# A change to a kernel

A Trainium2 kernel in raw Bass. Each change is traced through the code before it is run; then its result is given, and at the end why.

## The inputs

From the reference program:

~~~python
kernel_name = 'mk_prb_d2_jaxref_r8_0c3c84'
~~~

The reference program's inputs, by name, type and shape:

~~~text
L0_attn_x: float32 [8, 512, 128]
L0_attn_Q: float32 [64, 128, 16]
L0_attn_K: float32 [64, 128, 16]
L0_attn_V: float32 [64, 128, 16]
L0_attn_W: float32 [128, 64, 16]
L0_ffn_router_weight: float32 [32, 128]
L0_ffn_e_score_bias: float32 [32]
L0_ffn_gate_up_proj: float32 [32, 128, 128]
L0_ffn_down_proj: float32 [32, 128, 64]
L0_ffn_shared_gate_w: float32 [128, 128]
L0_ffn_shared_up_w: float32 [128, 128]
L0_ffn_shared_down_w: float32 [128, 128]
L1_attn_norm_w: float32 [128]
L1_attn_Wq: float32 [128, 128]
L1_attn_Wk: float32 [128, 64]
L1_attn_Wv: float32 [128, 64]
L1_attn_Wo: float32 [128, 128]
L1_attn_gate: float32 []
L1_attn_log_temperature: float32 []
L1_ffn_qweights: int32 [6, 128, 128]
L1_ffn_scales: float32 [6, 128, 8]
L1_ffn_biases: float32 [6, 128]
L1_ffn_lora_a: float32 [6, 32, 128]
L1_ffn_lora_b: float32 [6, 128, 32]
L1_ffn_ln_gamma: float32 [3, 128]
L1_ffn_ln_beta: float32 [3, 128]
~~~

## The kernel

This version passes the check below. Parts that the changes do not touch are left out, as marked.

~~~python
from contextlib import ExitStack
import concourse.bass as bass
from concourse import mybir
F32 = mybir.dt.float32
F32R = mybir.dt.float32r
BF16 = mybir.dt.bfloat16
I32 = mybir.dt.int32
U32 = mybir.dt.uint32
ACT = mybir.ActivationFunctionType
ALU = mybir.AluOpType
AX = mybir.AxisListType.X
P = 128
B, T, D = 8, 512, 128
TILES = T // P
H0, DQ = 16, 64
PAIRS = H0 // 2
E, I, TOPK = 32, 64, 6
UNITS = 1 + E // 2
H1, KV1, HD1 = 4, 2, 32
QKV1 = (H1 + 2 * KV1) * HD1
R, GROUP, NLIN = 32, 16, 6
BLOCKS = NLIN // 2
# ... lines 23 to 25 left out
NORM_MIN = 1e-12
NEG = -1e30
GONE = -3e38
TAKEN = 3e38
SCALE0 = (DQ / D) / DQ
OUT0 = 1.0 / H0
G = 4
ROUNDS0 = B * PAIRS
TT = B * TILES
LNS = 1 + BLOCKS
# ... lines 36 to 41 stand in the diff
def split_matmul(nc, out, lhs, rhs, start, stop, **kw):
    (lh, ll), (rh, rl) = lhs, rhs
    nc.tensor.matmul(out, lh, rh, start=start, stop=False, **kw)
    nc.tensor.matmul(out, lh, rl, start=False, stop=False, **kw)
    return nc.tensor.matmul(out, ll, rh, start=False, stop=stop, **kw)
class Chain:
    def __init__(self, eng, sem, base):
        self.eng, self.sem, self.base, self.n = eng, sem, base, 0
    def step(self, ins):
        ins.then_inc(self.sem, 1)
        self.n += 1
        self.eng.wait_ge(self.sem, self.base + self.n)
        return self
def build(nc, a, out_dram):
    with ExitStack() as ctx:
        def sb(name, shape, dt=F32):
            return ctx.enter_context(nc.sbuf_tensor(name, shape, dt))
        def sem(name):
            return ctx.enter_context(nc.semaphore(name))
        x_all = sb("x_all", [P, B, TILES, D])
        wraw = sb("wraw", [P, UNITS, 2 * P])
        wqkv_raw = wraw[:, 0:12, :].rearrange("p u n -> p (u n)")
        wqkv_hi = sb("wqkv_hi", [P, 3, PAIRS, P], F32R)
        wqkv_lo = sb("wqkv_lo", [P, 3, PAIRS, P], F32R)
        gu_hi = sb("gu_hi", [P, UNITS, 2 * P], F32R)
        gu_lo = sb("gu_lo", [P, UNITS, 2 * P], F32R)
        down = sb("down", [P, UNITS, D])
        w_out0 = sb("w_out0", [P, PAIRS, D])
        rw_raw = sb("rw_raw", [P, E])
        ebias = sb("ebias", [P, E])
        wqkv1 = sb("wqkv1", [P, QKV1])
        norm_w = sb("norm_w", [P, 1])
        wo1 = sb("wo1", [P, D])
        gate1 = sb("gate1", [P, 1])
        temp1 = sb("temp1", [P, 2])
        lin = sb("lin", [P, NLIN, D])
        la = sb("la", [R, NLIN, D])
        lb = sb("lb", [R, NLIN, D])
        bias_col = sb("bias_col", [P, NLIN])
        bias_row = sb("bias_row", [1, NLIN, D])
# ... lines 82 to 88 left out
        mhalf = sb("mhalf", [P, TT])
        stats = sb("stats", [P, TT, 6])
        mv = sb("mv", [P, TT, 2])
        var = sb("var", [P, TT])
        rstd = sb("rstd", [P, TT])
        xn = sb("xn", [P, TILES, D])
        xt_hi = sb("xt_hi", [P, T], F32R)
# ... lines 96 to 103 stand in the diff
        mneg = sb("mneg", [P, 2, TILES])
        rsum = sb("rsum", [P, 2, TILES])
        rinv = sb("rinv", [P, 2, TILES])
        probs = sb("probs", [P, 2 * HALF])
        pt = sb("pt", [P, 2, TILES, TILES, P])
        yt = sb("yt", [P, PAIRS, T])
        comb3 = sb("comb3", [P, TT, P], BF16)
        combt = sb("combt", [P, T], BF16)
        gst_hi = sb("gst_hi", [P, 2, 2 * P], F32R)
        gst_lo = sb("gst_lo", [P, 2, 2 * P], F32R)
        rsmall = sb("rsmall", [P, 2, TT])
        top8 = sb("top8", [P, TT, 8])
        mv_b = mv[:, :, :].rearrange("p (b t) s -> p b t s", t=TILES)
        rstd_b = rstd[:, :].rearrange("p (b t) -> p b t", t=TILES)
        comb3_b = comb3[:, :, :].rearrange("p (b t) e -> p b t e", t=TILES)
        flat_pt = pt[:, :, :, :, :].rearrange("p h j t q -> p (h j t q)")
        flat_yt = yt[:, :, :].rearrange("p n t -> p (n t)")
        qw = probs[:, 0:NLIN * D].rearrange("p (n d) -> p n d", n=NLIN).bitcast(I32)
        qs = probs[:, HALF:HALF + NLIN * D].rearrange("p (n d) -> p n d", n=NLIN)
        logits, rl, rexp, comb = (flat_yt[:, n * TT * E:(n + 1) * TT * E].rearrange("p (t e) -> p t e", e=E) for n in range(4))
        logits_b = logits.rearrange("p (b t) e -> p b t e", t=TILES)
        xn_setup = [flat_pt[:, s * T:(s + 1) * T].rearrange("p (t d) -> p t d", t=TILES) for s in range(2)]
# ... lines 126 to 131 stand in the diff
                flat_yt, wraw[:, :, :].rearrange("p u n -> p (u n)")]
        def rows(v):
            return v.rearrange("p (t n) -> p t n", t=TILES)
        xn1 = [rows(room[g][:, 0:T]) for g in range(G)]
        ht = [room[g][:, T:2 * T] for g in range(G)]
        gt = [room[g][:, 2 * T:3 * T] for g in range(G)]
        zn = [rows(room[g][:, 3 * T:4 * T]) for g in range(G)]
        qkv1 = [rows(room[g][:, 4 * T:6 * T]) for g in range(G)]
        kn1 = [rows(room[g][:, 6 * T:7 * T]) for g in range(G)]
        y1t = [room[g][:, 7 * T:8 * T] for g in range(G)]
        QK = (H1 + KV1) * HD1
        sq1 = [rows(room[g][:, 2 * T:2 * T + TILES * QK]) for g in range(G)]
        ss1 = sb("ss1", [P, G, TILES * (H1 + KV1)])
        rn1 = sb("rn1", [P, G, TILES * (H1 + KV1)])
        psum = ctx.enter_context(nc.psum_tensor("psum", [P, 8, 512], F32))
        bank = [psum[:, i, :] for i in range(8)]
        score_bank = bank[0:3]
        turn_bank = bank[3:5]
        Q0, Q1, Y = bank[5], bank[6], bank[7]
        ACC = Y
        UNIT_BANKS = [bank[0:3], [bank[3], bank[4], bank[6]]]
        x_loaded = sem("x_loaded")
        qkvw_loaded = sem("qkvw_loaded")
        guw_loaded = sem("guw_loaded")
        w_loaded = sem("w_loaded")
        const_ready = sem("const_ready")
        pool_setup = sem("pool_setup")
# ... lines 159 to 167 stand in the diff
        row_ready = sem("row_ready")
        tr_done = sem("tr_done")
        xt_hi_ready = sem("xt_hi_ready")
        xt_lo_ready = sem("xt_lo_ready")
        logits_done = sem("logits_done")
        rl_ready = sem("rl_ready")
        rexp_done = sem("rexp_done")
        comb_ready = sem("comb_ready")
# ... lines 176 to 186 stand in the diff
        exp_done = sem("exp_done")
        rinv_ready = sem("rinv_ready")
        normed = sem("normed")
        turned = sem("turned")
# ... lines 191 to 223 left out
        def wait_alone(eng, s, value):
            eng.wait_ge(s, value)
            eng.sem_inc(waits_over, 1)
# ... lines 227 to 231 left out
        def _(sp):
# ... lines 233 to 235 left out
            sp.dma_start(wqkv_raw, a["wqkv"]).then_inc(qkvw_loaded, 16)
            sp.wait_ge(lo_setup, 1)
            sp.dma_start(wraw[:, :, :], a["gu"]).then_inc(guw_loaded, 16)
            with sp.Fori(0, B) as b:
                dst = out_v[b, :, :, :]
                src = x_all[:, b, :, :]
                sp.wait_ge(rows_ready, b + (B + 1))
                sp.dma_start(dst, src).then_inc(stored, 16)
            sp.wait_ge(stored, 16 * B)
# ... lines 245 to 254 left out
        W_LOADS = 16 * len(small_loads)
        @block.gpsimd
        def _(pool):
            setup = Chain(pool, pool_setup, 0)
# ... lines 259 to 266 left out
            pool.memset(comb3[:, :, 3 * E:3 * E + 1], 1.0).then_inc(pool_setup, 1)
# ... lines 268 to 279 left out
            pool.memset(corr[:, :, E:E + 2], GONE).then_inc(const_ready, 1)
            pool.wait_ge(const_ready, 1)
            pool.wait_ge(var_ready, 1)
            for b in range(B):
                s = slice(b * TILES, (b + 1) * TILES)
                pool.tensor_tensor(rstd[:, s], var[:, s], mhalf[:, s], ALU.pow).then_inc(rstd_ready, 1)
            def stage_qk(n, p):
                pool.tensor_copy(wst_hi[:, :, :], wqkv_hi[:, 0:2, p, :]).then_inc(wst_ready, 1)
                pool.tensor_copy(wst_lo[:, :, :], wqkv_lo[:, 0:2, p, :]).then_inc(wst_ready, 1)
            def divide_by_sums(rnd):
                for c in range(NCH):
                    pool.wait_ge(rinv_ready, rnd * NCH + c + 1)
                    for h, t, _ in CHUNKS[c]:
                        w = P * (t + 1)
                        v = probs[:, h * HALF + PROB[t]:h * HALF + PROB[t] + w]
                        last = pool.tensor_tensor(v, v, rinv[:, h, SLOT[t]:SLOT[t] + 1].to_broadcast([P, w]), ALU.mult)
                    last.then_inc(normed, 1)
            def stage_gu(n, u, s):
                pool.tensor_copy(gst_hi[:, s, :], gu_hi[:, u, :]).then_inc(gst_ready, 1)
                pool.tensor_copy(gst_lo[:, s, :], gu_lo[:, u, :]).then_inc(gst_ready, 1)
            def stage_first(b):
                stage_qk(b * PAIRS, 0)
                wait_alone(pool, qk_done, (b * PAIRS + 1) * 2)
                stage_qk(b * PAIRS + 1, 1)
            def first_layer(b):
                with pool.Fori(0, PAIRS - 2) as p:
                    divide_by_sums(b * PAIRS + p)
                    wait_alone(pool, qk_done, (b * PAIRS + p) * 2 + 4)
                    stage_qk(b * PAIRS + p + 2, p + 2)
                for s in range(2):
                    divide_by_sums(b * PAIRS + PAIRS - 2 + s)
                    stage_gu(b * UNITS + s, s, s)
                wait_alone(pool, gu_done, b * UNITS + 1)
                stage_gu(b * UNITS + 2, 2, 0)
                with pool.Fori(0, (UNITS - 3) // 2) as i:
# ... lines 315 to 323 stand in the diff
            first_layer(B - 1)
            with pool.Fori(0, GROUPS) as q:
                n0 = q * G
                def inv_sqrt(n, g):
                    pool.wait_ge(var_ready, q * LNS * G + n + 2)
                    s = slice(g * TILES, (g + 1) * TILES)
                    pool.tensor_tensor(rstd[:, s], var[:, s], mhalf[:, s], ALU.pow).then_inc(rstd_ready, 1)
                for g in range(G):
                    inv_sqrt(g, g)
                for g in range(G):
                    s = slice(g * TILES, (g + 1) * TILES)
                    pool.wait_ge(ms_ready, n0 + g + 1)
                    pool.tensor_tensor(rsmall[:, 0, s], rsmall[:, 1, s], mhalf[:, s], ALU.pow).then_inc(rms_ready, 1)
                for i in range(STEPS):
# ... lines 338 to 341 left out
                    elif i < 2 * G:
                        g = i - G
                        wait_alone(pool, tr_done, n0 + (2 * B + g + 1))
                        pool.tensor_tensor(xn1[g], xn1[g], x_all[:, n0 + g, :, :], ALU.add).then_inc(xr_ready, 1)
# ... lines 346 to 348 left out
        def _(act):
            for dst, src in small_loads:
                act.dma_start(dst, src).then_inc(w_loaded, 16)
            act.wait_ge(qkvw_loaded, 16)
            act.activation(wqkv_hi[:, :, :, :].rearrange("p a b n -> p (a b n)"), wqkv_raw, ACT.Copy).then_inc(hi_setup, 1)
            with act.Fori(0, B // 2) as i:
# ... lines 355 to 375 stand in the diff
                    for h, t, o in CHUNKS[c]:
                        w = P * (t + 1)
                        s = slice(SLOT[t], SLOT[t] + 1)
                        last = act.activation(probs[:, h * HALF + PROB[t]:h * HALF + PROB[t] + w], score_bank[c % 3][:, o:o + w],
                                              ACT.Exp, bias=mneg[:, h, s], accum_out=rsum[:, h, s])
# ... lines 381 to 392 stand in the diff
                act.wait_ge(qk_done, n * 2 + 2)
                act.activation(qk_hi[:, 1, :], Q1, ACT.Copy).then_inc(qk_hi_ready, 1)
            def copy_y(n, dst):
                act.wait_ge(y_done, n + 1)
                act.activation(dst, Y, ACT.Copy).then_inc(y_ready, 1)
            def silu(n, s, wait_buffer):
                act.wait_ge(gu_done, n + 1)
                if wait_buffer:
                    act.wait_ge(hm_ready, n - 1)
# ... lines 402 to 425 stand in the diff
                silu(b * UNITS + 1, 1, False)
                silu(b * UNITS + 2, 0, True)
                with act.Fori(0, (UNITS - 3) // 2) as i:
                    for s in range(2):
                        silu(b * UNITS + i * 2 + (s + 3), (s + 1) % 2, True)
# ... lines 431 to 439 stand in the diff
            take_rows(B - 1)
            with act.Fori(0, GROUPS) as q:
                n0 = q * G
                for g in range(G):
                    act.wait_ge(row_ready, n0 + 2 * B + g + 1)
                    for t in range(TILES):
                        last = act.activation(gt[g][:, t * P:(t + 1) * P], xn1[g][:, t, :], ACT.Square,
                                              accum_out=rsmall[:, 0, g * TILES + t:g * TILES + t + 1])
                    last.then_inc(ssq_ready, 1)
                    act.wait_ge(tr_done, n0 + 2 * B + g + 1)
                    act.activation(ht[g], bank[g], ACT.Copy).then_inc(ht_ready, 1)
                for g in range(G):
                    act.wait_ge(qkv1_done, n0 + g + 1)
                    s = 4 + 2 * (g % 2)
                    act.activation(qkv1[g].rearrange("p t n -> p (t n)"), psum[:, s:s + 2, :].rearrange("p b n -> p (b n)"),
                                   ACT.Copy).then_inc(qkv1_ready, 1)
                def take_ffn(g):
                    act.wait_ge(ffn_done, n0 + g + 1)
                    act.activation(xn1[g].rearrange("p t d -> p (t d)"), bank[g], ACT.Copy).then_inc(ffn_ready, 1)
                for i in range(STEPS):
                    k, g = i // G, i % G
                    act.wait_ge(znt_done, n0 * BLOCKS + i + 1)
                    act.activation(gt[g], bank[4 + g], ACT.Gelu, scale=ln_g[:, k:k + 1], bias=ln_b[:, k:k + 1]).then_inc(gt_ready, 1)
# ... lines 463 to 467 left out
                split_qk(n0 + ROUNDS0, 1.0)
                for r in range(2 * G):
                    exps(n0 * 2 + ROUNDS0 + r, (lambda: take_rows1((r - 3) // 2)) if r % 2 == 1 and r > 1 else None)
                    if r % 2 == 1 and r < 2 * G - 1:
                        split_qk(n0 + ROUNDS0 + (r + 1) // 2, 1.0)
# ... lines 473 to 476 left out
        GROUP_LINKS = (2 * LNS + 4) * G
        @block.vector
        def _(dve):
            chain = Chain(dve, dve_chain, 0)
            dve.wait_ge(x_loaded, X_LOADS)
            for t in range(TT):
                last = dve.bn_stats(stats[:, t, :], x_all[:, t // TILES, t % TILES, :])
            chain.step(last)
            for t in range(TT):
                last = dve.bn_aggr(mv[:, t, :], stats[:, t, :])
            chain.step(last)
            dve.tensor_scalar(var[:, :], mv[:, :, 1], EPS, None, ALU.add).then_inc(var_ready, 1)
            def norm_rows(b, dst):
                for t in range(TILES):
                    last = dve.tensor_scalar(dst[:, t, :], x_all[:, b, t, :], mv_b[:, b, t, 0:1], rstd_b[:, b, t:t + 1],
                                             ALU.subtract, ALU.mult)
                last.then_inc(row_ready, 1)
# ... lines 494 to 555 stand in the diff
            def split_qk(n, scale):
                dve.wait_ge(qk_hi_ready, n * 2 + 1)
                dve.scalar_tensor_tensor(qk_lo[:, 0, :], Q0, scale, qk_hi[:, 0, :].bitcast(F32),
                                         ALU.mult, ALU.subtract).then_inc(qk_lo_ready, 1)
                dve.wait_ge(qk_hi_ready, n * 2 + 2)
                dve.tensor_tensor(qk_lo[:, 1, :], Q1, qk_hi[:, 1, :].bitcast(F32), ALU.subtract).then_inc(qk_lo_ready, 1)
            def take_turned(rnd, c):
                dve.wait_ge(turned, rnd * NCH + c + 1)
# ... lines 564 to 566 left out
            def row_maxima(rnd, c):
                dve.wait_ge(scored, rnd * NCH + c + 1)
                for h, t, o in CHUNKS[c]:
                    last = dve.tensor_reduce(mneg[:, h, SLOT[t]:SLOT[t] + 1], score_bank[c % 3][:, o:o + P * (t + 1)], AX, ALU.max, negate=True)
                last.then_inc(max_ready, 1)
            def invert_sums(rnd, c):
                dve.wait_ge(exp_done, rnd * NCH + c + 1)
# ... lines 574 to 579 stand in the diff
                    if turn is not None:
                        take_turned(turn, c)
                    if score is not None:
                        row_maxima(score, c)
                        if c >= LAG:
                            invert_sums(score, c - LAG)
                if score is not None:
                    for c in range(NCH - LAG, NCH):
                        invert_sums(score, c)
            def hidden(n, s, wait_buffer):
                dve.wait_ge(silu_done, n + 1)
                dve.tensor_tensor(sg[:, s, :], sg[:, s, :], UNIT_BANKS[s][1], ALU.mult).then_inc(su_done, 1)
# ... lines 592 to 594 left out
                dve.tensor_tensor(hm[:, s, :], sg[:, s, :], UNIT_BANKS[s][2], ALU.mult).then_inc(hm_ready, 1)
            def first_pair(b):
                split_xt(b)
                split_qk(b * PAIRS, SCALE0)
                attend(None, b * PAIRS)
                split_qk(b * PAIRS + 1, SCALE0)
            def first_layer(b, last=False):
                with dve.Fori(0, PAIRS - 2) as p:
                    pair = b * PAIRS + p
                    attend(pair, pair + 1)
                    split_qk(pair + 2, SCALE0)
                pair = b * PAIRS + PAIRS - 1
                attend(pair - 1, pair)
                attend(pair, None)
                for u in range(3):
                    hidden(b * UNITS + u, u % 2, b * UNITS + 1 if u == 2 else None)
                if not last:
                    wait_alone(dve, tr_done, b + (B + 1))
                    norm_rows(b + 1, xn)
# ... lines 614 to 621 stand in the diff
            first_layer(B - 1, last=True)
            setup_links = chain.n
            with dve.Fori(0, GROUPS) as q:
                n0 = q * G
                chain = Chain(dve, dve_chain, q * GROUP_LINKS + setup_links)
                def row_stats(n, g, src):
                    s = slice(g * TILES, (g + 1) * TILES)
                    for t in range(TILES):
                        last = dve.bn_stats(stats[:, g * TILES + t, :], src[:, t, :])
                    chain.step(last)
# ... lines 632 to 634 left out
                    chain.step(last)
                    dve.tensor_scalar(var[:, s], mv[:, s, 1], EPS, None, ALU.add).then_inc(var_ready, 1)
                def norm_rows1(n, g, src, dst, out_sem):
                    dve.wait_ge(rstd_ready, q * LNS * G + (B + n + 1))
                    for t in range(TILES):
                        k = g * TILES + t
                        last = dve.tensor_scalar(dst[:, t, :], src[:, t, :], mv[:, k, 0:1], rstd[:, k:k + 1],
                                                 ALU.subtract, ALU.mult)
                    last.then_inc(out_sem, 1)
                def scale_qkv(g):
                    dve.wait_ge(rms_ready, n0 + g + 1)
                    dve.wait_ge(qkv1_ready, n0 + g + 1)
                    rms = rsmall[:, 0, g * TILES:(g + 1) * TILES]
# ... lines 648 to 663 left out
                def add_hidden(i):
                    k, g = i // G, i % G
                    dve.wait_ge(f_done, n0 * (BLOCKS - 1) + i + 1)
                    dve.scalar_tensor_tensor(ht[g], bank[g], bias_col[:, 2 * k + 1:2 * k + 2], ht[g], ALU.add, ALU.add).then_inc(h_ready, 1)
                dve.wait_ge(rows_ready, n0 + B)
# ... lines 669 to 674 left out
                for g in range(G):
                    dve.wait_ge(ssq_ready, n0 + g + 1)
                    s = slice(g * TILES, (g + 1) * TILES)
                    dve.tensor_scalar(rsmall[:, 1, s], rsmall[:, 0, s], 1.0 / D, EPS_RMS, ALU.mult, ALU.add).then_inc(ms_ready, 1)
# ... lines 679 to 691 left out
                for r in range(2 * G + 1):
                    rnd = n0 * 2 + ROUNDS0 + r
                    attend(n0 * 2 + (ROUNDS0 + r - 1) if r else None, rnd if r < 2 * G else None)
                    if r % 2 == 1 and r < 2 * G - 1:
                        split_qk(n0 + ROUNDS0 + (r + 1) // 2, 1.0)
                assert chain.n == GROUP_LINKS, chain.n
        @block.tensor
        def _(pe):
# ... lines 700 to 705 left out
            pe.wait_ge(const_ready, 1)
            def turn_rows(b, s):
                pe.wait_ge(row_ready, b + 1)
                transpose_rows(bank[s], xn_setup[s]).then_inc(tr_done, 1)
            def router_logits(b, s):
                pe.wait_ge(xt_copied, b + 1)
                for t in range(TILES):
                    last = mm(bank[2 + s][:, t * E:(t + 1) * E], xt_setup[s][:, t * P:(t + 1) * P], rw_raw[:, :], start=True, stop=True)
# ... lines 714 to 716 left out
            with pe.Fori(0, B // 2 - 1) as i:
                for s in range(2):
                    router_logits(i * 2 + s, s)
                    turn_rows(i * 2 + (s + 2), s)
            router_logits(B - 2, 0)
# ... lines 722 to 744 stand in the diff
                sc = score_bank[c % 3]
                for i, (h, t, o) in enumerate(CHUNKS[c]):
                    r = head_rows[h]
                    w = P * (t + 1)
                    qs_, ks = slice(t * P, (t + 1) * P), slice(0, w)
                    split_matmul(nc, sc[:, o:o + w], (qk_hi[r, 0, qs_], qk_lo[r, 0, qs_]), (qk_hi[r, 1, ks], qk_lo[r, 1, ks]), i == 0, False, **K)
                    last = mm(sc[:, o + w - P:o + w], identb[:, :], causal[:, :], start=False, stop=True, **K)
                last.then_inc(scored, 1)
            def turn_chunk(rnd, c):
                pe.wait_ge(normed, rnd * NCH + c + 1)
                if c >= 2:
                    pe.wait_ge(pt_ready, rnd * NCH + (c - 1))
# ... lines 757 to 761 left out
            def attend(turn, score, head_rows, qk, first_round=False, middle=None, ahead=None):
                for c in range(NCH):
                    if turn is not None and not (c == 0 and ahead is not None):
                        turn_chunk(turn, c)
                    if score is not None:
                        if c == 0:
                            pe.wait_ge(qk_lo_ready, qk * 2 + 2)
                        score_chunk(score, c, head_rows, first_round)
                    if c == 0 and ahead is not None:
                        ahead()
                        turn_chunk(turn, c)
                    if c == 2 and middle is not None:
                        middle()
            def weigh_values(rnd, v, m, col0):
                pe.wait_ge(pt_ready, rnd * NCH + NCH)
                for k in range(TILES):
                    for h in range(2):
                        c = col0 + h * m
                        last = mm(Y[c:c + m, k * P:T], v(k, h), pt[:, h, k, k:TILES, :].rearrange("p t q -> p (t q)"),
                                  start=(k == 0), stop=(k == TILES - 1), tile_position=(0, c), **K)
                last.then_inc(y_done, 1)
            ROWS0 = [slice(0, DQ), slice(DQ, 2 * DQ)]
            def weigh_pair(n):
                pe.wait_ge(v_ready, n + 1)
                weigh_values(n, lambda k, h: v0[:, k, h * DQ:(h + 1) * DQ], DQ, 0)
            def project_unit(u, n, s, wait_bank):
# ... lines 788 to 790 left out
                for i in range(2):
                    split_matmul(nc, UNIT_BANKS[s][i], (gst_hi[:, s, i * P:(i + 1) * P], gst_lo[:, s, i * P:(i + 1) * P]),
                                 (xt_hi[:, :], xt_lo[:, :]), True, True)
# ... lines 794 to 799 left out
            def project_out(t):
                for p in range(PAIRS):
                    last = mm(ACC[:, t * P:(t + 1) * P], yt[:, p, t * P:(t + 1) * P], w_out0[:, p, :], start=False, stop=False, **K)
                return last
# ... lines 804 to 815 stand in the diff
                        pe.wait_ge(qk_lo_ready, b * PAIRS * 2 + 2)
                    score_chunk(b * PAIRS, c, ROWS0, True)
# ... lines 818 to 831 stand in the diff
                wait_alone(pe, combt_ready, b + 1)
                project_unit(0, b * UNITS, 0, False)
                for c in range(3, NCH):
                    turn_chunk(pair, c)
                weigh_pair(pair)
                project_unit(1, b * UNITS + 1, 1, False)
                pe.wait_ge(y_ready, pair + 1)
# ... lines 839 to 842 left out
                with pe.Fori(0, (UNITS - 3) // 2) as i:
                    for s in range(2):
                        n = b * UNITS + i * 2 + (s + 3)
                        project_unit(i * 2 + (s + 3), n, (s + 1) % 2, True)
# ... lines 847 to 873 stand in the diff
                    pe.wait_ge(row_ready, n0 + 2 * B + g + 1)
                    transpose_rows(bank[g], xn1[g]).then_inc(tr_done, 1)
                for g in range(G):
# ... lines 877 to 880 left out
                    o = psum[:, s:s + 2, :].rearrange("p b n -> p (b n)")
# ... lines 882 to 884 left out
                def turn_qk(g):
                    pe.wait_ge(qkn_ready, n0 + g + 1)
                    transpose_rows(Q0, qkv1[g][:, :, 0:H1 * HD1]).then_inc(qk_done, 1)
                    transpose_rows(Q1, kn1[g]).then_inc(qk_done, 1)
# ... lines 889 to 892 left out
                def ffn_in(i):
# ... lines 894 to 896 left out
                    mm(bank[g], ones[0:1, :], bias_row[0:1, 2 * k, :].unsqueeze(1).to_broadcast([1, TILES, D]), start=True, stop=False, **K)
                    for t in range(TILES):
                        last = mm(bank[g][:, t * P:(t + 1) * P], ht[g][:, t * P:(t + 1) * P], lin[:, 2 * k, :], start=False, stop=True, **K)
                    last.then_inc(lin_done, 1)
                def ffn_out(i):
                    k, g = i // G, i % G
                    pe.wait_ge(gt_ready, n0 * BLOCKS + i + 1)
                    if k < BLOCKS - 1:
                        mm(bank[g], lin[:, 2 * k + 1, :], gt[g], start=True, stop=True).then_inc(f_done, 1)
# ... lines 906 to 915 left out
                for i in range(STEPS + 2):
# ... lines 917 to 920 left out
                    if 1 <= i <= STEPS:
                        pe.wait_ge(zn_ready, n0 * BLOCKS + i)
                        transpose_rows(bank[4 + (i - 1) % G], zn[(i - 1) % G]).then_inc(znt_done, 1)
# ... lines 924 to 934 left out
                for r in range(2 * G):
# ... lines 936 to 940 left out
                    if odd and r < 2 * G - 1:
                        if r > 1:
                            pe.wait_ge(rows_ready, n0 + (B + (r - 1) // 2))
# ... lines 944 to 994 left out
~~~

## The check

Each version is built for the chip and then run in the instruction-level simulator with its race detector on. The run must end, and the outputs must be finite and agree with the reference within bounds. A version can fail by a data race, a semaphore race, a deadlock, NaN or inf, wrong values, a read of memory that it has not written, or a refusal by the build. The simulator fills memory that was never written with NaN and refuses most reads of bytes that still belong to an earlier tile.

## Change 1, to the kernel above

~~~diff
--- before.py
+++ after.py
@@ -36,6 +36,8 @@
 STEPS = BLOCKS * G
 CHUNKS = [[(0, 3, 0)], [(1, 3, 0)], [(0, 2, 0), (0, 0, 384)], [(1, 2, 0), (1, 0, 384)], [(0, 1, 0)], [(1, 1, 0)]]
 NCH = len(CHUNKS)
+VHALVES = H0 * DQ // 512
+FILLS = TILES * VHALVES
 SLOT = {3: 0, 2: 1, 0: 2, 1: 3}
 PROB = {3: 0, 2: 512, 0: 896, 1: 1024}
 HALF = 1280
@@ -96,8 +98,6 @@
         xt_lo = sb("xt_lo", [P, T], F32R)
         wst_hi = sb("wst_hi", [P, 2, P], F32R)
         wst_lo = sb("wst_lo", [P, 2, P], F32R)
-        wv_hi = sb("wv_hi", [P, P], F32R)
-        wv_lo = sb("wv_lo", [P, P], F32R)
         qk_hi = sb("qk_hi", [P, 2, T], F32R)
         qk_lo = sb("qk_lo", [P, 2, T], F32R)
         v0 = sb("v0", [P, TILES, P])
@@ -126,6 +126,9 @@
         xt_setup = [flat_pt[:, (2 + s) * T:(3 + s) * T] for s in range(2)]
         corr = flat_pt[:, 4 * T:4 * T + TT * (E + 2)].rearrange("p (t e) -> p t e", e=E + 2)
         left = flat_pt[:, 0:TT * (E + 2)].rearrange("p (t e) -> p t e", e=E + 2)
+        lora = flat_pt[:, 4 * T + TT * (E + 2):4 * T + TT * (E + 2) + NLIN * D]
+        v_all = wraw[:, :, :].rearrange("p u n -> p (u n)")[:, 0:TILES * H0 * DQ].rearrange("p (t n) -> p t n", t=TILES)
+        v_pairs = v_all.rearrange("p t (n m) -> p t n m", m=P)
         sg = probs[:, 0:2 * T].rearrange("p (s t) -> p s t", s=2)
         hm = probs[:, 2 * T:4 * T].rearrange("p (s t) -> p s t", s=2)
         room = [gu_hi[:, :, :].bitcast(F32).rearrange("p u n -> p (u n)"), gu_lo[:, :, :].bitcast(F32).rearrange("p u n -> p (u n)"),
@@ -159,9 +162,10 @@
         hi_setup = sem("hi_setup")
         lo_setup = sem("lo_setup")
         xt_copied = sem("xt_copied")
-        dve_setup = sem("dve_setup")
         act_setup = sem("act_setup")
         lora_done = sem("lora_done")
+        lora_taken = sem("lora_taken")
+        lin_ready = sem("lin_ready")
         dve_chain = sem("dve_chain")
         var_ready = sem("var_ready")
         rstd_ready = sem("rstd_ready")
@@ -176,11 +180,11 @@
         combt_done = sem("combt_done")
         combt_ready = sem("combt_ready")
         wst_ready = sem("wst_ready")
-        wv_ready = sem("wv_ready")
         qk_done = sem("qk_done")
         qk_hi_ready = sem("qk_hi_ready")
         qk_lo_ready = sem("qk_lo_ready")
         v_done = sem("v_done")
+        v_taken = sem("v_taken")
         v_ready = sem("v_ready")
         scored = sem("scored")
         max_ready = sem("max_ready")
@@ -315,9 +319,20 @@
                     for s in range(2):
                         wait_alone(pool, gu_done, b * UNITS + i * 2 + s + 2)
                         stage_gu(b * UNITS + i * 2 + s + 3, i * 2 + (s + 3), (s + 1) % 2)
+            pool.wait_ge(lo_setup, 1)
+            stage_qk(0, 0)
+            pool.wait_ge(hi_setup, 2)
+            pool.tensor_tensor(gu_lo[:, :, :], wraw[:, :, :], gu_hi[:, :, :].bitcast(F32), ALU.subtract).then_inc(lo_setup, 1)
+            pool.wait_ge(w_loaded, W_LOADS)
+            setup.step(pool.tensor_copy(lin[:, :, :], qw))
+            setup.step(pool.tensor_scalar(lin[:, :, :], lin[:, :, :], 1.0 / 7.5, -1.0, ALU.mult, ALU.add))
+            setup.step(pool.tensor_tensor(lin[:, :, :], lin[:, :, :], qs, ALU.mult))
+            pool.wait_ge(lora_taken, 2)
+            pool.tensor_tensor(lin[:, :, :].rearrange("p i o -> p (i o)"), lin[:, :, :].rearrange("p i o -> p (i o)"), lora,
+                               ALU.add).then_inc(lin_ready, 1)
+            pool.wait_ge(qk_done, 2)
+            stage_qk(1, 1)
             pool.wait_ge(lo_setup, 2)
-            pool.wait_ge(hi_setup, 2)
-            stage_first(0)
             with pool.Fori(0, B - 1) as b:
                 first_layer(b)
                 stage_first(b + 1)
@@ -355,21 +370,19 @@
                 for s in range(2):
                     act.wait_ge(tr_done, i * 2 + s + 1)
                     act.activation(xt_setup[s], bank[s], ACT.Copy).then_inc(xt_copied, 1)
-            act.wait_ge(guw_loaded, 16)
-            act.activation(gu_hi[:, :, :], wraw[:, :, :], ACT.Copy).then_inc(hi_setup, 1)
-            act.wait_ge(rl_ready, 1)
-            act.activation(rexp, rl, ACT.Exp).then_inc(rexp_done, 1)
             act.wait_ge(w_loaded, W_LOADS)
             act.activation(w_out0[:, :, :], w_out0[:, :, :], ACT.Copy, scale=OUT0).then_inc(act_setup, 1)
             act.activation(wqkv1[:, :], wqkv1[:, :], ACT.Copy, scale=norm_w[:, 0:1]).then_inc(act_setup, 1)
             act.activation(wo1[:, :], wo1[:, :], ACT.Copy, scale=gate1[:, 0:1]).then_inc(act_setup, 1)
             act.activation(temp1[:, 1:2], temp1[:, 0:1], ACT.Exp).then_inc(act_setup, 1)
+            act.wait_ge(lora_done, 1)
+            act.activation(lora[:, 0:512], bank[6], ACT.Copy).then_inc(lora_taken, 1)
+            act.activation(lora[:, 512:NLIN * D], bank[7][:, 0:NLIN * D - 512], ACT.Copy).then_inc(lora_taken, 1)
+            act.wait_ge(guw_loaded, 16)
+            act.activation(gu_hi[:, :, :], wraw[:, :, :], ACT.Copy).then_inc(hi_setup, 1)
             def copy_xt(n):
                 act.wait_ge(tr_done, n + (B + 1))
                 act.activation(xt_hi[:, :], Q0, ACT.Copy).then_inc(xt_hi_ready, 1)
-            def stage_v(p):
-                act.activation(wv_hi[:, :], wqkv_hi[:, 2, p, :], ACT.Copy).then_inc(wv_ready, 1)
-                act.activation(wv_lo[:, :], wqkv_lo[:, 2, p, :], ACT.Copy).then_inc(wv_ready, 1)
             def exps(rnd, middle=None):
                 for c in range(NCH):
                     act.wait_ge(max_ready, rnd * NCH + c + 1)
@@ -381,12 +394,13 @@
                     last.then_inc(exp_done, 1)
                     if c == 2 and middle is not None:
                         middle()
-            def values(n, p):
-                copy_v(n)
-                stage_v(p)
-            def copy_v(n):
-                act.wait_ge(v_done, n + 1)
-                act.activation(v0[:, :, :].rearrange("p t n -> p (t n)"), Q0, ACT.Copy).then_inc(v_ready, 1)
+            def take_values(b):
+                for f in range(FILLS):
+                    t, half = f // VHALVES, f % VHALVES
+                    act.wait_ge(v_done, b * FILLS + f + 1)
+                    act.activation(v_all[:, t, half * 512:(half + 1) * 512], bank[3 + f % 2], ACT.Copy).then_inc(v_taken, 1)
+            def stage_v(n, p):
+                act.activation(v0[:, :, :], v_pairs[:, :, p, :], ACT.Copy).then_inc(v_ready, 1)
             def split_qk(n, scale):
                 act.wait_ge(qk_done, n * 2 + 1)
                 act.activation(qk_hi[:, 0, :], Q0, ACT.Copy, scale=scale).then_inc(qk_hi_ready, 1)
@@ -402,24 +416,26 @@
                 act.activation(sg[:, s, :], UNIT_BANKS[s][0], ACT.Silu).then_inc(silu_done, 1)
             def store_rows(n, src):
                 act.activation(x_all[:, n, :, :].rearrange("p t d -> p (t d)"), src, ACT.Copy).then_inc(rows_ready, 1)
-            def first_pair(b):
-                copy_xt(b)
-                split_qk(b * PAIRS, SCALE0)
+            def copy_combt(b):
                 act.wait_ge(combt_done, b + 1)
                 act.activation(combt[:, :], bank[4].bitcast(BF16)[:, 0:T], ACT.Copy).then_inc(combt_ready, 1)
-                stage_v(0)
+            def first_pair(b):
+                take_values(b)
+                act.wait_ge(v_taken, b * FILLS + FILLS)
+                stage_v(b * PAIRS, 0)
                 exps(b * PAIRS)
                 split_qk(b * PAIRS + 1, SCALE0)
             def first_layer(b):
                 with act.Fori(0, PAIRS - 2) as p:
                     pair = b * PAIRS + p
-                    exps(pair + 1, lambda: values(pair, p + 1))
+                    exps(pair + 1)
                     split_qk(pair + 2, SCALE0)
                     copy_y(pair, yt[:, p, :])
+                    stage_v(pair + 1, p + 1)
                 pair = b * PAIRS + PAIRS - 1
-                exps(pair, lambda: values(pair - 1, PAIRS - 1))
+                exps(pair)
                 copy_y(pair - 1, yt[:, PAIRS - 2, :])
-                copy_v(pair)
+                stage_v(pair, PAIRS - 1)
                 act.wait_ge(turned, pair * NCH + NCH)
                 silu(b * UNITS, 0, False)
                 copy_y(pair, yt[:, PAIRS - 1, :])
@@ -431,9 +447,18 @@
             def take_rows(b):
                 act.wait_ge(acc_done, b + 1)
                 store_rows(b, ACC)
+            copy_xt(0)
+            act.wait_ge(rl_ready, 1)
+            act.activation(rexp, rl, ACT.Exp).then_inc(rexp_done, 1)
+            split_qk(0, SCALE0)
+            act.wait_ge(lo_setup, 2)
             first_pair(0)
+            copy_combt(0)
             with act.Fori(0, B - 1) as b:
                 first_layer(b)
+                copy_xt(b + 1)
+                split_qk((b + 1) * PAIRS, SCALE0)
+                copy_combt(b + 1)
                 first_pair(b + 1)
                 take_rows(b)
             first_layer(B - 1)
@@ -494,62 +519,6 @@
             def take_logits(b, s):
                 dve.wait_ge(logits_done, b + 1)
                 dve.tensor_copy(logits_b[:, b, :, :], bank[2 + s][:, 0:TILES * E].rearrange("p (t e) -> p t e", e=E)).then_inc(dve_chain, 1)
-            for s in range(2):
-                dve.wait_ge(rstd_ready, s + 1)
-                norm_rows(s, xn_setup[s])
-            dve.wait_ge(hi_setup, 1)
-            dve.tensor_tensor(wqkv_lo[:, :, :, :].rearrange("p a b n -> p (a b n)"), wqkv_raw,
-                              wqkv_hi[:, :, :, :].rearrange("p a b n -> p (a b n)").bitcast(F32), ALU.subtract).then_inc(lo_setup, 1)
-            dve.wait_ge(rstd_ready, B)
-            with dve.Fori(0, B // 2 - 1) as i:
-                for s in range(2):
-                    take_logits(i * 2 + s, s)
-                    norm_rows(i * 2 + (s + 2), xn_setup[s])
-            for s in range(2):
-                take_logits(B - 2 + s, s)
-            chain.n += B
-            dve.wait_ge(dve_chain, chain.n)
-            def over_experts(v):
-                return v.unsqueeze(2).to_broadcast([P, TT, E])
-            sm, ri = rsmall[:, 0, :], rsmall[:, 1, :]
-            chain.step(dve.tensor_reduce(sm, logits, AX, ALU.max, negate=True))
-            dve.tensor_tensor(rl, logits, over_experts(sm), ALU.add).then_inc(rl_ready, 1)
-            dve.wait_ge(hi_setup, 2)
-            dve.tensor_tensor(gu_lo[:, :, :], wraw[:, :, :], gu_hi[:, :, :].bitcast(F32), ALU.subtract).then_inc(lo_setup, 1)
-            dve.wait_ge(w_loaded, W_LOADS)
-            dve.wait_ge(rexp_done, 1)
-            chain.step(dve.tensor_reduce(sm, rexp, AX, ALU.add))
-            chain.step(dve.reciprocal(ri, sm))
-            chain.step(dve.tensor_tensor(rl, rexp, over_experts(ri), ALU.mult))
-            chain.step(dve.tensor_tensor(corr[:, :, 0:E], rl, ebias[:, :].unsqueeze(1).to_broadcast([P, TT, E]), ALU.add))
-            for t in range(TT):
-                last = dve.max(top8[:, t, :], corr[:, t, 0:E])
-            chain.step(last)
-            chain.step(dve.memset(top8[:, :, TOPK:8], GONE))
-            dve.wait_ge(const_ready, 1)
-            for t in range(TT):
-                last = dve.match_replace(left[:, t, :], top8[:, t, :], corr[:, t, :], TAKEN)
-            chain.step(last)
-            chain.step(dve.tensor_tensor(comb, left[:, :, 0:E], corr[:, :, 0:E], ALU.not_equal))
-            chain.step(dve.tensor_tensor(comb, comb, rl, ALU.mult))
-            chain.step(dve.tensor_reduce(sm, comb, AX, ALU.add))
-            chain.step(dve.tensor_scalar(sm, sm, NORM_MIN, None, ALU.max))
-            chain.step(dve.reciprocal(ri, sm))
-            chain.step(dve.tensor_tensor(comb, comb, over_experts(ri), ALU.mult))
-            chain.step(dve.tensor_copy(comb3[:, :, 0:E], comb))
-            chain.step(dve.tensor_tensor(comb, comb, comb3[:, :, 0:E], ALU.subtract))
-            chain.step(dve.tensor_copy(comb3[:, :, E:2 * E], comb))
-            dve.tensor_tensor(comb3[:, :, 2 * E:3 * E], comb, comb3[:, :, E:2 * E], ALU.subtract).then_inc(comb_ready, 1)
-            dve.tensor_copy(lin[:, :, :], qw).then_inc(dve_setup, 1)
-            dve.wait_ge(dve_setup, 1)
-            dve.tensor_scalar(lin[:, :, :], lin[:, :, :], 1.0 / 7.5, -1.0, ALU.mult, ALU.add).then_inc(dve_setup, 1)
-            dve.wait_ge(dve_setup, 2)
-            dve.tensor_tensor(lin[:, :, :], lin[:, :, :], qs, ALU.mult).then_inc(dve_setup, 1)
-            dve.wait_ge(dve_setup, 3)
-            dve.wait_ge(lora_done, 1)
-            lin_v = lin[:, :, :].rearrange("p i o -> p (i o)")
-            dve.tensor_tensor(lin_v[:, 0:512], lin_v[:, 0:512], bank[4], ALU.add).then_inc(dve_setup, 1)
-            dve.tensor_tensor(lin_v[:, 512:768], lin_v[:, 512:768], bank[5][:, 0:256], ALU.add).then_inc(dve_setup, 1)
             def split_xt(b):
                 dve.wait_ge(xt_hi_ready, b + 1)
                 dve.tensor_tensor(xt_lo[:, :], Q0, xt_hi[:, :].bitcast(F32), ALU.subtract).then_inc(xt_lo_ready, 1)
@@ -574,6 +543,61 @@
                 h, s = CHUNKS[c][0][0], SLOT[CHUNKS[c][0][1]]
                 s = slice(s, s + len(CHUNKS[c]))
                 dve.reciprocal(rinv[:, h, s], rsum[:, h, s]).then_inc(rinv_ready, 1)
+            for s in range(2):
+                dve.wait_ge(rstd_ready, s + 1)
+                norm_rows(s, xn_setup[s])
+            dve.wait_ge(hi_setup, 1)
+            dve.tensor_tensor(wqkv_lo[:, :, :, :].rearrange("p a b n -> p (a b n)"), wqkv_raw,
+                              wqkv_hi[:, :, :, :].rearrange("p a b n -> p (a b n)").bitcast(F32), ALU.subtract).then_inc(lo_setup, 1)
+            dve.wait_ge(rstd_ready, B)
+            with dve.Fori(0, B // 2 - 1) as i:
+                for s in range(2):
+                    take_logits(i * 2 + s, s)
+                    norm_rows(i * 2 + (s + 2), xn_setup[s])
+            for s in range(2):
+                take_logits(B - 2 + s, s)
+            chain.n += B
+            dve.wait_ge(dve_chain, chain.n)
+            norm_rows(0, xn)
+            def over_experts(v):
+                return v.unsqueeze(2).to_broadcast([P, TT, E])
+            sm, ri = rsmall[:, 0, :], rsmall[:, 1, :]
+            chain.step(dve.tensor_reduce(sm, logits, AX, ALU.max, negate=True))
+            dve.tensor_tensor(rl, logits, over_experts(sm), ALU.add).then_inc(rl_ready, 1)
+            split_xt(0)
+            dve.wait_ge(rexp_done, 1)
+            chain.step(dve.tensor_reduce(sm, rexp, AX, ALU.add))
+            chain.step(dve.reciprocal(ri, sm))
+            split_qk(0, SCALE0)
+            chain.step(dve.tensor_tensor(rl, rexp, over_experts(ri), ALU.mult))
+            dve.wait_ge(w_loaded, W_LOADS)
+            chain.step(dve.tensor_tensor(corr[:, :, 0:E], rl, ebias[:, :].unsqueeze(1).to_broadcast([P, TT, E]), ALU.add))
+            for t in range(TT):
+                last = dve.max(top8[:, t, :], corr[:, t, 0:E])
+            chain.step(last)
+            for c in range(3):
+                row_maxima(0, c)
+            chain.step(dve.memset(top8[:, :, TOPK:8], GONE))
+            dve.wait_ge(const_ready, 1)
+            for t in range(TT):
+                last = dve.match_replace(left[:, t, :], top8[:, t, :], corr[:, t, :], TAKEN)
+            chain.step(last)
+            for c in range(3):
+                row_maxima(0, c + 3)
+                invert_sums(0, c)
+            chain.step(dve.tensor_tensor(comb, left[:, :, 0:E], corr[:, :, 0:E], ALU.not_equal))
+            chain.step(dve.tensor_tensor(comb, comb, rl, ALU.mult))
+            chain.step(dve.tensor_reduce(sm, comb, AX, ALU.add))
+            chain.step(dve.tensor_scalar(sm, sm, NORM_MIN, None, ALU.max))
+            chain.step(dve.reciprocal(ri, sm))
+            chain.step(dve.tensor_tensor(comb, comb, over_experts(ri), ALU.mult))
+            for c in range(3, NCH):
+                invert_sums(0, c)
+            split_qk(1, SCALE0)
+            chain.step(dve.tensor_copy(comb3[:, :, 0:E], comb))
+            chain.step(dve.tensor_tensor(comb, comb, comb3[:, :, 0:E], ALU.subtract))
+            chain.step(dve.tensor_copy(comb3[:, :, E:2 * E], comb))
+            dve.tensor_tensor(comb3[:, :, 2 * E:3 * E], comb, comb3[:, :, E:2 * E], ALU.subtract).then_inc(comb_ready, 1)
             LAG = 2
             def attend(turn, score):
                 for c in range(NCH):
@@ -614,8 +638,6 @@
                 with dve.Fori(0, (UNITS - 3) // 2) as i:
                     for s in range(2):
                         hidden(b * UNITS + i * 2 + (s + 3), (s + 1) % 2, b * UNITS + i * 2 + (s + 2))
-            norm_rows(0, xn)
-            first_pair(0)
             with dve.Fori(0, B - 1) as b:
                 first_layer(b)
                 first_pair(b + 1)
@@ -722,23 +744,24 @@
             router_logits(B - 1, 1)
             pe.wait_ge(w_loaded, W_LOADS)
             for i in range(NLIN):
-                o = psum[:, 4:6, :].rearrange("p b n -> p (b n)")[:, i * D:(i + 1) * D]
+                o = psum[:, 6:8, :].rearrange("p b n -> p (b n)")[:, i * D:(i + 1) * D]
                 last = mm(o, la[:, i, :], lb[:, i, :], start=True, stop=True)
             last.then_inc(lora_done, 1)
-            pe.wait_ge(act_setup, 4)
-            pe.wait_ge(comb_ready, 1)
-            pe.wait_ge(dve_setup, 5)
-            pe.wait_ge(lo_setup, 2)
+            pe.wait_ge(lora_taken, 2)
             def project_qk(n):
                 pe.wait_ge(wst_ready, n * 2 + 2)
                 for i, rb in enumerate((Q0, Q1)):
                     split_matmul(nc, rb, (wst_hi[:, i, :], wst_lo[:, i, :]), (xt_hi[:, :], xt_lo[:, :]), True, True).then_inc(qk_done, 1)
-            def project_v(n):
-                pe.wait_ge(wv_ready, n * 2 + 2)
-                for t in range(TILES):
-                    c = slice(t * P, (t + 1) * P)
-                    last = split_matmul(nc, Q0[:, c], (xt_hi[:, c], xt_lo[:, c]), (wv_hi[:, :], wv_lo[:, :]), True, True)
-                last.then_inc(v_done, 1)
+            def project_values(b):
+                for f in range(FILLS):
+                    t, half = f // VHALVES, f % VHALVES
+                    if f >= 2:
+                        pe.wait_ge(v_taken, b * FILLS + f - 1)
+                    elif f == 1 and not isinstance(b, int):
+                        pe.wait_ge(combt_ready, b + 1)
+                    c, n = slice(t * P, (t + 1) * P), PAIRS // VHALVES
+                    w = [v[:, 2, half * n:(half + 1) * n, :].rearrange("p n m -> p (n m)") for v in (wqkv_hi, wqkv_lo)]
+                    split_matmul(nc, bank[3 + f % 2], (xt_hi[:, c], xt_lo[:, c]), w, True, True).then_inc(v_done, 1)
             def score_chunk(rnd, c, head_rows, first_round):
                 if c >= 3 or not first_round:
                     pe.wait_ge(exp_done, rnd * NCH + (c - 2))
@@ -804,12 +827,14 @@
             def first_rows(b):
                 pe.wait_ge(row_ready, b + (B + 1))
                 transpose_rows(Q0, xn).then_inc(tr_done, 1)
-            def first_projection(b):
+            def turn_weights(b):
                 for t in range(TILES):
                     last = nc.tensor.transpose(bank[4].bitcast(BF16)[:, t * P:(t + 1) * P], comb3_b[:, b, t, :], identb[:, :])
                 last.then_inc(combt_done, 1)
+            def first_projections(b):
                 pe.wait_ge(xt_lo_ready, b + 1)
                 project_qk(b * PAIRS)
+                project_values(b)
             def first_scores(b, chunks):
                 for c in chunks:
                     if c == 0:
@@ -818,14 +843,12 @@
             def first_layer(b):
                 with pe.Fori(0, PAIRS - 2) as p:
                     pair = b * PAIRS + p
-                    attend(pair, pair + 1, ROWS0, pair + 1, middle=lambda: project_v(pair))
-                    wait_alone(pe, v_ready, pair + 1)
+                    attend(pair, pair + 1, ROWS0, pair + 1)
                     project_qk(pair + 2)
                     weigh_pair(pair)
                 pair = b * PAIRS + PAIRS - 1
-                attend(pair - 1, pair, ROWS0, pair, middle=lambda: project_v(pair - 1))
+                attend(pair - 1, pair, ROWS0, pair)
                 weigh_pair(pair - 1)
-                project_v(pair)
                 for c in range(3):
                     turn_chunk(pair, c)
                 wait_alone(pe, exp_done, pair * NCH + NCH)
@@ -847,27 +870,34 @@
                         unit_down(i * 2 + (s + 2), n - 1, s % 2)
             def last_unit(b):
                 unit_down(UNITS - 1, b * UNITS + UNITS - 1, (UNITS - 1) % 2)
+            pe.wait_ge(lo_setup, 1)
             first_rows(0)
-            first_projection(0)
+            first_projections(0)
             first_scores(0, range(NCH))
             project_qk(1)
+            pe.wait_ge(comb_ready, 1)
+            pe.wait_ge(v_taken, FILLS)
+            turn_weights(0)
+            pe.wait_ge(act_setup, 4)
             with pe.Fori(0, B - 1) as b:
                 first_layer(b)
                 first_rows(b + 1)
                 project_out(0)
                 last_unit(b)
-                first_projection(b + 1)
+                turn_weights(b + 1)
+                first_projections(b + 1)
+                first_scores(b + 1, range(3))
                 project_out(1)
-                first_scores(b + 1, range(3))
-                project_out(2)
                 first_scores(b + 1, range(3, NCH))
                 project_qk((b + 1) * PAIRS + 1)
+                project_out(2)
                 project_out(3).then_inc(acc_done, 1)
             first_layer(B - 1)
             last_unit(B - 1)
             for t in range(TILES):
                 last = project_out(t)
             last.then_inc(acc_done, 1)
+            pe.wait_ge(lin_ready, 1)
             with pe.Fori(0, GROUPS) as q:
                 n0 = q * G
                 for g in range(G):
~~~

### Trace

1. Hunks in order.
- Constants: `VHALVES` = 16*64//512 = 2, `FILLS` = 8.
- `wv_hi`/`wv_lo` go.
- New views: `lora` in `flat_pt`; `v_all`/`v_pairs` over `wraw`.
- Semaphores: `dve_setup` and `wv_ready` go; `lora_taken`, `lin_ready` and `v_taken` come.
- Pool: `gu_lo` and the whole `lin` preparation move here, between `stage_qk(0, 0)` and `stage_qk(1, 1)`.
- ACT: drains banks 6 and 7 into `lora`; `take_values` copies banks 3/4 into `v_all`; `stage_v` copies `v_all` to `v0`; the start is reordered.
- DVE: setup is interleaved with round 0 (`split_xt(0)`, `split_qk(0)`, `row_maxima(0, ...)`).
- PE: lora moves to banks 6/7, `project_values` replaces `project_v`, and the waits on `dve_setup` 5, `lo_setup` 2, `comb_ready` and `act_setup` are dropped or moved.

2. Extents. `flat_pt` has 2*4*4*128 = 4096 columns. `corr` spans 2048 to 3136 (32*34 = 1088), and `lora` spans 3136 to 3904. `left` spans 0 to 1088. Nothing overlaps `lora`, and it fits. `v_all` takes 4096 of the 17*256 = 4352 columns of `wraw`. Two [P, P] tensors are freed, so space shrinks.

3. Is `wraw` overwritten too early by `take_values(0)`? Readers are `wqkv_hi` (ACT), `wqkv_lo` (DVE, `lo_setup` 1), `gu_hi` (ACT) and `gu_lo` (Pool, `lo_setup` 2). ACT runs `act.wait_ge(lo_setup, 2)` before `first_pair(0)`, and Pool's increment itself follows `pool.wait_ge(lo_setup, 1)` and `hi_setup` 2. All readers are covered.

4. Lora path. PE writes 768 columns over banks 6 and 7, ACT waits `lora_done` and copies 512 + 256, and PE waits `lora_taken` 2 before Q1 (bank 6) or Y is reused. Pool adds `lora` after `lora_taken` 2. `pt` gets its first transposes only after `normed` for round 0, which Pool gives after that add. No gap there.

5. Startup deadlock? PE: `lo_setup` 1, then `first_rows(0)` wants `row_ready` 9, from `norm_rows(0, xn)` (8 earlier increments plus one). ACT `copy_xt(0)` then `rexp` wants `rl_ready`, given before DVE blocks in `split_xt(0)`, which `copy_xt(0)` feeds. `project_qk(0)` wants `wst_ready` 2, from `stage_qk(0, 0)`. `project_values(0)` wants `v_taken`, which ACT gives after `lo_setup` 2; Pool needs `hi_setup` 2, already issued by ACT from the gate/up load. Scores chunks 0 to 2, then chunk 3 wants `exp_done` 1. DVE gives `max_ready` 1 to 3 early and 4 to 6 after `match_replace`. `project_qk(1)` wants `wst_ready` 4 from Pool after `qk_done` 2. The chain runs through.

6. Now the moved `lin` reads. `qw` is `probs[:, 0:768]` and `qs` is `probs[:, 1280:2048]`. In the earlier code DVE read them, and PE's `pe.wait_ge(dve_setup, 5)` stood before any projection, so scores and exps followed. That wait is removed. What orders them now against `exps(0)`, whose chunk 0 writes `probs[:, 0:512]` and chunk 1 writes `probs[:, 1280:1792]`?

7. Pool's order: `gu_lo` gives `lo_setup` 2, then `w_loaded`, then `tensor_copy(lin, qw)`, `tensor_scalar`, `tensor_tensor(..., qs, ...)`, then `lin_ready`, then `stage_qk(1, 1)` giving `wst_ready` 3 and 4. The first increments another engine can see after the reads are `pool_setup` 's, `lin_ready` and `wst_ready` 3/4.

8. Everything before ACT's first Exp of round 0: `lo_setup` 2 (before the reads), `v_done` 1 to 8, `v_taken` 8, `max_ready` 1. `max_ready` 1 follows `scored` 1 and DVE's chain, whose printed waits are `rstd_ready`, `hi_setup`, `xt_hi_ready`, `rexp_done`, `qk_hi_ready`, `w_loaded`. `scored` 1 follows `qk_lo_ready` 2, which follows `qk_done` 2, which follows `wst_ready` 2 from `stage_qk(0, 0)`, ahead of `gu_lo`. `v_done` follows `xt_lo_ready` 1 and `v_taken`. `lin_ready` is waited only by PE before the second layer. `wst_ready` 4 gates `project_qk(1)`, after `first_scores(0, range(NCH))`.

9. Could a line in `exps` itself close it? Its body is fully printed: `act.wait_ge(max_ready, rnd * NCH + c + 1)`, then the activations. No wait on `pool_setup` or `lin_ready`. `score_chunk` adds only `exp_done`. So Pool's read of `qw` and `qs` and ACT's writes of the same `probs` bytes are unordered in both directions. The Trainium skill says engines are independent processors and unsynchronised access to one memory is a hazard.

10. How close in time? After `lo_setup` 2 ACT does eight 512-column copies and one more, while Pool does three 768-column passes, the last reading `qs`. Pool may well finish first, leaving values right; still no semaphore carries that order, and a race detector that follows semaphores reports it.

11. Remaining places. Does `setup.step` count the un-stepped `pool_setup` increment of `comb3`? The lines just after it are left out, so this stays undecided. `comb3` to `turn_weights(0)`: `comb_ready` 1 precedes it; bank 4 is free after `v_taken` 8. In the loop, bank 4 for `turn_weights(b + 1)` follows `last_unit`, and `project_values` f = 1 waits `combt_ready` b+1. `v0` reuse: `stage_v(pair + 1)` follows `copy_y(pair)`, hence `y_done`, so weighing has finished. `act_setup` 4 comes before the first `project_out`. `take_rows(b)` comes after `split_qk` of the next pair, whose `project_qk` PE issues before `project_out(2)`, so no cycle. Logits in bank 3 are taken before `norm_rows(0, xn)`, hence before `project_values`.

12. Weighing. One fault is certain by ordering: Pool's reads of `probs` through `qw`/`qs` against the Exp writes of round 0, opened by dropping `dve_setup` 5. Wrong values would need Pool to be slower; the race report should come first. The unseen `pool_setup` count is a lesser risk. The forecast is a data race.

Verdict before the run: it fails with a data race (chance of passing: 14 in 100).

### Result

The version failed with a data race.

~~~text
RaceCondition: Single-core race (core 0)
WRITE(probs) without proper synchronization with prior op READ(probs) which is Pool instruction #33, but this WRITE is only synchronized with Pool instructions through #32.
Prior Instruction I-142 :  PL TensorCopy wait:S[w_loaded]>=368 out=[dt.float32@lin_set:[[768, 128], [1, 768]]] in=[dt.int32@probs_set:[[2560, 128], [1, 768]]]  update:S[pool_setup]++1
Current Instruction I-950 : ACT Activation wait:S[max_ready]>=1 out=[dt.float32@probs_set:[[2560, 128], [1, 512]], dt.float32@rsum_set:[[8, 128], [1, 1]]] in=[dt.float32@psum_set:[[4096, 128], [1, 512]], dt.float32@mneg_set:[[8, 128], [1, 1]], 1, 0] func=ActivationFunctionType.Exp  update:S[exp_done]++1
~~~

## Trying a fix

Steps 6 to 9 found it: I-142 is Pool's `tensor_copy` of `qw`, I-950 the Exp of `exps(0)`, chunk 0, and `max_ready` carries Pool only through #32. The repair must order ACT after both reads; `lin_ready` 1, incremented after `qs` is read too, supplies that.

~~~diff
--- before.py
+++ after.py
@@ -453,4 +453,5 @@
             split_qk(0, SCALE0)
             act.wait_ge(lo_setup, 2)
+            act.wait_ge(lin_ready, 1)
             first_pair(0)
             copy_combt(0)
~~~

Every `probs` write of round 0 now follows Pool's last read of `qw` and `qs`. No cycle appears: Pool needs `w_loaded`, `lora_taken` 2 and `hi_setup` 2, all given without this wait, and `lin_ready` is incremented only once. What remains is a second fault hidden by the first, chiefly the `pool_setup` count, which likely rests on left-out lines, or an order inside the rearranged first round. Both weigh less than the closed fault. Chance of passing: 82 in 100.

The patched version failed with a data race.

~~~text
PsumBankConflict: PSUM bank conflict (core 0): PE WRITE(psum) and the earlier Activation READ(psum) both use PSUM bank 4, partitions 0-31, and nothing orders them: the earlier instruction is Activation instruction #63 and engine PE is only synchronized with Activation instructions through #62. Two engines may not access one 2048-byte PSUM bank within the same 32-partition quadrant at the same time, reads included and whether or not their bytes overlap (here partitions 0-127 on Activation and 0-127 on PE): the bank is one single-ported RAM per partition and the hardware does not arbitrate. On trn2 the NEFF runs to completion and NRT reports TRAINIUM_NC_ERROR_TYPE_PSUM_COLLISION (NRT_EXEC_COMPLETED_WITH_ERR, code 1004), a colliding read can return corrupted data and a colliding Activation or DVE write is mostly dropped; measured for every pairing of a PE write, an Activation read or write and a DVE read or write in one block, clean across quadrants and across banks. Order the two with a semaphore wait, or put them on different banks. (neuron-cc's scheduler fences such pairs, in a pass 
~~~

### A second try, on top of the first

The `probs` race is gone, and a second fault that it hid now shows. The text is cut at its end. PE writes bank 4 while Activation #63 reads it. With 23 loads (`w_loaded` 368) on ACT's queue, its instructions through `split_qk(1, SCALE0)` number 62, so #63 is likely `copy_combt(0)`. PE's `qk_lo_ready` wait for round 1 carries ACT only through #62; `turn_chunk(0, 1)` then writes `turn_bank`, whose second entry is bank 4. Change 1 moved `turn_weights(0)` after the projections, and the first `combt_ready` wait stands far later, before `project_unit(0, ...)`. Inside the loop `project_values` waits at f = 1, but b = 0 is exempt there. The repair must hold PE until `combt_ready` 1 before `first_layer(0)`; a wait in the shared loop would repeat an order that later rows already have.

~~~diff
--- before.py
+++ after.py
@@ -880,4 +880,5 @@
             pe.wait_ge(v_taken, FILLS)
             turn_weights(0)
+            pe.wait_ge(combt_ready, 1)
             pe.wait_ge(act_setup, 4)
             with pe.Fori(0, B - 1) as b:
~~~

PE's first turned chunks now follow ACT's read of bank 4. No cycle: before `copy_combt(0)`, ACT needs only scores, `project_qk(1)` and `combt_done` 1, all issued by PE ahead of the wait. The next `combt_ready` increment follows PE's later `turn_weights(1)`, so the count is safe. Banks 3, 5, 6 and 7 trace as ordered at the printed places; a third hidden fault in the loop or in a left-out line is the remaining risk. Chance of passing: 85 in 100.

The patched version passed the check.

The run confirms that both conflicts are gone; it was not run on a chip. The patch cures them and keeps the change. `lin_ready` also makes Exp wait for the `lora` add, more than `probs` needs, and it holds the copies of `take_values(0)` back too. "ACT needs only scores, ..." omits `max_ready`, `lo_setup` 2 and `lin_ready`. Try 2's naming of #63, marked likely, rests on a recount. That `turn_chunk(0, 1)` is the write to bank 4 rests on lines of `turn_chunk` that are left out.

## Why change 1 failed

The deciding rule is the one the first message states: a write needs proper synchronization with the earlier read, here a semaphore path from Pool's read to ACT's write. Before the change, DVE read `qw` and `qs`, and `pe.wait_ge(dve_setup, 5)` held back every projection, hence every score and every Exp into `probs`.

The second fault falls under the PSUM rule in its message: two engines may not access one bank within the same quadrant at the same time, so a new write to the bank needs a semaphore path from the other engine's read. Before the change ACT copied `combt` ahead of `exps(0)`. PE's turns wait for `normed`, which rests on those Exps, so the copy always came first.

A chip could be harmed by either. The Trainium skill's architecture page says that engines run in parallel, and that unsynced access to one memory is a real hazard and, on PSUM, a hardware error. An early Exp would corrupt `lin`. How often either would happen is not run.

The trace in hindsight. Steps 6 to 9 decided the first fault: the same buffer, the same two engines, and `lo_setup` 2 raised before the reads.

Step 8 is false in two lists. "whose printed waits are `rstd_ready`, `hi_setup`, `xt_hi_ready`, `rexp_done`, `qk_hi_ready`, `w_loaded`" omits `x_loaded`, `logits_done` and `dve_chain`, all met before `max_ready` 1. Its opening list of everything before the Exp leaves out ACT's waits on `qkvw_loaded`, `tr_done`, `w_loaded`, `lora_done`, `guw_loaded`, `rl_ready` and `qk_done`. None follows Pool's `qw` read, so the conclusion stands.

Step 11's doubt over the `pool_setup` count rested on left-out lines. The patched version keeps the `setup.step` calls, so that doubt is closed in the simulator. Its clause on bank 4 after `last_unit` rests on left-out lines too. For the first round, step 11 asks only whether bank 4 is free for `turn_weights(0)`. It never asks what holds PE's next use of the bank, in `turn_bank`, until `copy_combt(0)` has read it. That was the second fault, hidden until the first was mended, so step 12's count of one certain fault was short of what the kernel held.

To carry over. When setup reads of a shared buffer move to another engine and a wait on them is dropped, check that some increment that the last of those reads carries, or that comes after they complete, is waited for, directly or through a chain, before the buffer's first new write. An earlier increment from the same engine, like `lo_setup` 2 here, does not cover them. When a read of a PSUM bank moves later, as `copy_combt(0)` did, ask the same of the bank's next writer, and of the first iteration apart from the loop.
